# A change to a kernel

A Trainium2 kernel in raw Bass. Each change is traced through the code before it is run; then its result is given, and at the end why.

## The inputs

The reference program's inputs, by name, type and shape:

~~~text
x: float32 [16, 112, 256]
ctx_1024: float32 [16, 375, 256]
fside_BxSxS2_0: float32 [16, 112, 375]
mask_BxSxS2_ik1: int32 [16, 112, 375]
g_xattn: float32 [1]
g_ffn: float32 [1]
L0_xattn_wq_k: float32 [256, 256]
L0_xattn_wq_b: float32 [256]
L0_xattn_wk_k: float32 [256, 256]
L0_xattn_wk_b: float32 [256]
L0_xattn_wv_k: float32 [256, 256]
L0_xattn_wv_b: float32 [256]
L0_xattn_wo_k: float32 [256, 256]
L0_xattn_wo_b: float32 [256]
L0_ffn_norm_weight: float32 [256]
L0_ffn_router_w: float32 [8, 256]
L0_ffn_sw1: float32 [256, 1024]
L0_ffn_sb1: float32 [1024]
L0_ffn_sw2: float32 [1024, 256]
L0_ffn_sb2: float32 [256]
L0_ffn_ew1: float32 [8, 256, 1024]
L0_ffn_eb1: float32 [8, 1024]
L0_ffn_ew2: float32 [8, 1024, 256]
L0_ffn_eb2: float32 [8, 256]
~~~

## The kernel

This version passes the check below. Parts that the changes do not touch are left out, as marked.

~~~python
from contextlib import ExitStack
import concourse.bass as bass
from concourse import mybir
F32, F16, I32 = mybir.dt.float32, mybir.dt.float16, mybir.dt.int32
ALU = mybir.AluOpType
ACT = mybir.ActivationFunctionType
AX = mybir.AxisListType
P = 128
B, S, D = 16, 112, 256
S2, H = 375, 16
DH = D // H
T = B * S
NT = T // P
NTP = 8
KC = 3
KP = S2 // KC
ND = D // P
E, F = 8, 1024
NF = F // P
W2_CUTS = 4
TILE = 256
ST = T // TILE
RT = (2 * T + E * (TILE - 1)) // TILE
ZEROS = B - 4
ZT = -(-(RT + 2) // ZEROS)
ROWS = ZT * ZEROS * TILE
assert ROWS >= (RT + 2) * TILE
RW = 2 * D + 4
YPAD = 4
YROWS = YPAD + 2 * T
SMALLS = 10
PROBS = 8
BIAS_TILES = 2
LEAD = 4
QB = 4
QC = B // QB
Q_TILES = [range(-(-c * QB * S // P), -(-(c + 1) * QB * S // P)) for c in range(QC)]
FIRST, OTHERS = slice(0, Q_TILES[0].stop), slice(Q_TILES[0].stop, NT)
W_ORDER = (1, 0, 2, 3)
HI, LO = 0, 1
PASSES = ((HI, HI), (HI, LO), (LO, HI))
QUAD = 4
ORDER = [h + d for h in range(0, H, 2 * QUAD) for d in (0, 2, 4, 6, 1, 3, 5, 7)]
SLOT = 64
STACK = 3 * DH
PAIR = SLOT + STACK
AT = 2 * QUAD
S2P = KC * P
BACK = 2
LN_EPS, RMS_EPS = 1e-5, 1e-8
BIG = 3.0e38
DOUBLES = NT // 2
PJ_FROM = 11
def flamingo_block(nc, x, ctx, gp, mask, g_xattn, g_ffn, wq, bq, wk, bk, wv, bv, wo, bo, nw, router,
                   sw1, sb1, sw2, sb2, ew1, eb1, ew2, eb2, out):
    x_rows = x.rearrange("b s d -> (b s) d")
    out_rows = out.rearrange("b s d -> (b s) d")
    k_scratch = nc.dram_tensor("k_scratch", (B, H, STACK, S2), F16, kind="Internal").ap()
    q_scratch = nc.dram_tensor("q_scratch", (H, STACK, T), F16, kind="Internal").ap()
    x_sent = nc.dram_tensor("x_sent", (ROWS, RW), F16, kind="Internal").ap()
    y_back = nc.dram_tensor("y_back", (YROWS, D), F32, kind="Internal").ap()
    with ExitStack() as st:
        def sb(name, shape, dt):
            return st.enter_context(nc.sbuf_tensor(name, shape, dt))
        def sem(name):
            return st.enter_context(nc.semaphore(name))
        x_sb = sb("x_sb", [P, NT, D], F32)
        xnT = sb("xnT", [P, 2, ND, T], F16)
        oT = xnT
        x2T = xnT
        qT_all = sb("qT", [P, max(2 * ND * T, NT * RW)], F16)
        qT = qT_all[:, 0:2 * ND * T].rearrange("p (a b t) -> p a b t", a=2, b=ND)
        xpair = qT_all[:, 0:NT * RW].rearrange("p (i c) -> p i c", i=NT)
        xwords = qT_all[:, 0:NT * RW].bitcast(F32).rearrange("p (i c) -> p i c", i=NT)[:, :, D:D + 2]
        arena = sb("arena", [P, H // 2 * T // 2], F32)
        QW = 2 * H * P // 2
        qb_words = arena[:, 0:QW]
        qb = qb_words.bitcast(F16).rearrange("p (a j e t) -> p a j e t", a=2, j=H // 2, e=2)
        probsT = arena[0:KP, QW:QW + AT * KC * S].rearrange("p (n c q) -> p n c q", n=AT, c=KC)
        hid32 = arena[:, 0:NF * TILE].rearrange("p (f n) -> p f n", f=NF)
        hid = arena[:, NF * TILE:2 * NF * TILE].bitcast(F16).rearrange("p (a f n) -> p a f n", a=2, f=NF)
        back = arena[:, 0:NT * 2 * D].rearrange("p (i c d) -> p i c d", i=NT, c=2)
        ARENA, XN2 = H // 2 * T // 2, H // 2 * T // 2 - 9 * D
        assert XN2 >= QW + AT * KC * S and (NT - 9) * D <= QW
        xn2 = [arena[:, at:at + D] for at in ((XN2 + i * D) % ARENA for i in range(NT))]
        kst_all = sb("kst", [P, H * S2], F16)
        kst = kst_all[:, :].rearrange("p (a j k) -> p a j k", a=2, j=H // 2)
        kT = sb("kT", [P, 2, ND, S2], F16)
        ctx_in = sb("ctx_in", [KP, 2, KC, D], F32)
        ctx_pair = sb("ctx_pair", [KP, 2, KC, D], F16)
        ctxT = sb("ctxT", [P, 2, ND, S2P], F16)
        mask_in = sb("mask_in", [S, 2, S2], I32)
        neg = sb("neg", [S, 2, S2], F32)
# ... lines 94 to 97 left out
        XT = 2 * ND * TILE
        xT = probs_all[:, :].bitcast(F16)[:, 0:2 * XT]
        negmax = sb("negmax", [S, 2, H], F32)
        rowsum = sb("rowsum", [S, 2, H], F32)
        rinv = sb("rinv", [S, H], F32)
        rrow = sb("rrow", [S, H, DH], F32)
        rT = sb("rT", [P, ND, S], F32)
        o32 = sb("o32", [P, ND, S], F32)
        wpair = sb("wpair", [P, 4, 2, ND, D], F16)
        bcol_in = sb("bcol_in", [4, P], F32)
        bcol = sb("bcol", [P, 4], F32)
        BV_ROWS = (0, 32)
        bv_in = sb("bv_in", [BV_ROWS[1] + 1, D], F32)
        bv_high = sb("bv_high", [BV_ROWS[1] + 1, D], F16)
        bv_rows = sb("bv_rows", [P, D], F16)
        bv_ones = sb("bv_ones", [P, P], F16)
        bo_bc = sb("bo_bc", [P, D], F32)
        nw_bc = sb("nw_bc", [P, D], F32)
        b1 = sb("b1", [P, NF, E + 1], F32)
        sb2_bc = sb("sb2_bc", [P, D], F32)
        b2_bc = kst_all[:, :].bitcast(F32)[:, 0:E * D].rearrange("p (e d) -> p e d", e=E)
        r_in = sb("r_in", [E, D], F32)
        routerT = sb("routerT", [P, 2, ND, E], F16)
        gates = sb("gates", [P, 2], F32)
        ident = sb("ident", [P, P], F32)
        ident16 = sb("ident16", [P, P], F16)
        tri = sb("tri", [P, P], F16)
        ones16 = sb("ones16", [P, P], F16)
        stats = sb("stats", [P, NT, 6], F32)
        mv = sb("mv", [P, NT, 2], F32)
        nrm = sb("nrm", [P, 8, NT], F32)
        rt = sb("rt", [P, 6, NT, E], F32)
        order = sb("order", [P, E], F32)
        before = sb("before", [P, 2, NTP + NT, E], F32)
        top = sb("top", [P, 10, NT], F32)
        count16 = sb("count16", [P, 3, NT, E], F16)
        est = sb("est", [P, 6, E + E], F32)
        est_i = sb("est_i", [P, 2, E], I32)
        tile_of = sb("tile_of", [P, E + 2], I32)
        token_row = sb("token_row", [P, NT], I32)
        words_in = sb("words_in", [P, TILE // P, RW - 2 * D], F16)
        words = words_in[:, :, :].bitcast(F32)
        dest = sb("dest", [P, TILE // P], I32)
        slots = sb("slots", [P, 2, NT], I32)
        w1s = sb("w1s", [P, ND, F], F32)
        w2s = sb("w2s", [P, NF, D], F32)
        wstage = w2s[:, :, :].rearrange("p (n c) d -> p n c d", n=4)
        b1_in = w1s[0:E + 1, 0]
        w1 = sb("w1", [P, 2, 2, ND, F], F16)
        w2 = sb("w2", [P, 2, 2, NF, D], F16)
        PAD = 2 * DH
        values_pad = [w[0:KP, 1].rearrange("p a n c -> p (a n c)").bitcast(F32)[:, 0:KC * (H + 1) * PAD].rearrange(
            "p (c n) -> p c n", c=KC) for w in (w1, w2)]
        xn = w1[:, 0].rearrange("p a c f -> p (a c f)").bitcast(F32).rearrange("p (i d) -> p i d", d=D)
        NX = 2 * ND * F // 2 // D
        y_sb = sb("y_sb", [P, TILE // P, D], F32)
        zero = y_sb[:, :, :].rearrange("p a d -> p (a d)").bitcast(F16)
        ps = st.enter_context(nc.psum_tensor("ps", [P, 8, 512], F32))
        SC, PT, OB, PR = (0, 1), (2, 3), (4, 5), (6, 7)
        PJ = (4, 6, 7)
        in_x, in_w = [sem(f"in_x{n}") for n in range(QC)], [sem(f"in_wa{n}") for n in range(4)]
        in_small, in_bias = sem("in_small"), sem("in_bias")
        in_ctx = [sem(f"in_ctx{p}") for p in range(2)]
        in_mask = [sem(f"in_mask{p}") for p in range(2)]
        in_gp = [sem(f"in_gp{p}") for p in range(2)]
        consts = sem("consts")
        dve_step, act_step = sem("dve_step"), sem("act_step")
        dve_ask, act_ask, act_gave = sem("dve_ask"), sem("act_ask"), sem("act_gave")
        w_hi, w_lo = sem("w_hi"), sem("w_lo")
        small_T, small_out = sem("small_T"), sem("small_out")
        xn_made, xn_T, xn_hi, xn_lo = sem("xn_made"), sem("xn_T"), sem("xn_hi"), sem("xn_lo")
        q_mm, q_hi, q_lo = sem("q_mm"), sem("q_hi"), sem("q_lo")
        q_out = [sem(f"q_out{c}") for c in range(QC)]
        q_in = [sem(f"q_in{p}") for p in range(2)]
        bo_made, resid = sem("bo_made"), sem("resid")
        neg_made, bias_rows, ctx_pad = sem("neg_made"), sem("bias_rows"), sem("ctx_pad")
        ctx_hi, ctx_lo = sem("ctx_hi"), sem("ctx_lo")
        prep_mm, prep_act, prep_lo = sem("prep_mm"), sem("prep_act"), sem("prep_lo")
# ... lines 176 to 195 left out
        w1_hi, w1_lo, w2_hi, w2_lo = sem("w1_hi"), sem("w1_lo"), sem("w2_hi"), sem("w2_lo")
        xT_in, words_sent = sem("xT_in"), sem("words_sent")
        h_mm, h_relu, h_hi, h_split = sem("h_mm"), sem("h_relu"), sem("h_hi"), sem("h_split")
        y_mm, y_made, y_out = sem("y_mm"), sem("y_made"), sem("y_out")
# ... lines 200 to 203 left out
        SC_FREE, PROBS_FREE, PT_FREE, AT_FREE, O_FREE, Y_FREE = 2, PROBS, 2, 2, 2, 16 * TILE // P
        def bank(n, rows, cols):
            return ps[0:rows, n, 0:cols]
        POOL_HEADS = (2, 6, 8, 12)
        NPOOL, NDVE = len(POOL_HEADS), H - len(POOL_HEADS)
        def by_pool(n):
            return sum(m <= n for m in POOL_HEADS)
        def by_dve(n):
            return n + 1 - by_pool(n)
        CTX0, CTX1, GP, KEYS0, KEYS1, VALUES2, VALUES01 = range(7)
        def prep_bank(p, use):
            return PR[(p + use) % 2]
        def turned_ctx(k, at):
            return ps[:, at, 0:KC * P].bitcast(F16).rearrange("p (a c n) -> p a c n", a=2, c=KC)
        def turned_sums(at):
            return ps[:, at, 256:256 + ND * S].rearrange("p (c q) -> p c q", c=ND)
        @block.sync
        def _(sp):
            w_of = (wq, wk, wv, wo)
            def load_x(n):
                tiles = slice(Q_TILES[n].start, Q_TILES[n].stop)
                rows = slice(tiles.start * P, tiles.stop * P)
                sp.dma_start(x_sb[:, tiles], x_rows[rows].rearrange("(i p) d -> p i d", p=P)).then_inc(in_x[n], 16)
            def load_attention_weights(n):
                sp.dma_start(wstage[:, n], w_of[n].rearrange("(c p) n -> p c n", p=P)).then_inc(in_w[n], 16)
            def load_context(b, p):
                sp.dma_start(ctx_in[:, p], ctx[bass.ds(b, 1)].rearrange("a (c p) d -> p (a c) d", p=KP)).then_inc(in_ctx[p], 16)
            def load_mask(b, p):
                sp.dma_start(mask_in[:, p], mask[bass.ds(b, 1)].rearrange("a q k -> q (a k)")).then_inc(in_mask[p], 16)
            def load_group_prob(b, p):
                sp.dma_start(gp_in[:, p], gp[bass.ds(b, 1)].rearrange("a q k -> q (a k)")).then_inc(in_gp[p], 16)
            load_x(0)
            load_attention_weights(W_ORDER[0])
# ... lines 237 to 260 left out
            def store_keys(b, m):
                high, low = sp.compute_val(7 * b + 1 + KEYS0 + m), sp.compute_val(2 * b + 1 + m)
                rows = k_scratch[bass.ds(b, 1), m * H // ND:(m + 1) * H // ND].rearrange("a h (d n) k -> (a h d) n k", n=3)
                sp.wait_ge(in_x[0], 16)
                sp.wait_ge(prep_act, high)
                sp.dma_start(rows[:, 0:2], kT[:, HI, m].unsqueeze(1).to_broadcast([P, 2, S2])).then_inc(k_out[m], 16)
                sp.wait_ge(in_x[0], 16)
                sp.wait_ge(prep_lo, low)
                sp.dma_start(rows[:, 2], kT[:, LO, m]).then_inc(k_out[m], 16)
            def stack_keys(b, p, m):
                stored = sp.compute_val(32 * b + 32)
                sp.wait_ge(in_x[0], 16)
                sp.wait_ge(k_out[m], stored)
                heads = k_scratch[bass.ds(b, 1), m * H // ND:(m + 1) * H // ND].rearrange("a h r k -> (a h) r k")
                for par in range(2):
                    lo, pairs = par * SLOT, slice(m * H // 2 // ND, (m + 1) * H // 2 // ND)
                    sp.dma_start(kst[lo:lo + STACK, p, pairs], heads.rearrange("(j e) r k -> e r j k", e=2)[par]
                                 ).then_inc(k_in[p][m], 16)
            def load_up(e):
                if e > 0:
                    sp.wait_ge(w1_lo, e + 1)
                sp.dma_start(w1s[:, :, :], ew1[e].rearrange("(c p) f -> p c f", p=P)).then_inc(in_w1, 16)
            def load_down(e):
                if e > 0:
                    sp.wait_ge(w2_lo, 1 + W2_CUTS * e)
                sp.dma_start(w2s[:, :, :], ew2[e].rearrange("(c p) d -> p c d", p=P)).then_inc(in_w2, 16)
            def store_queries(c):
                cols = slice(c * QB * S, (c + 1) * QB * S)
                for m in range(ND):
                    rows = q_scratch[m * H // ND:(m + 1) * H // ND, :, cols].rearrange("h (d n) t -> (h d) n t", n=3)
                    sp.wait_ge(q_hi, ND * c + m + 1)
                    sp.dma_start(rows[:, 0:3:2], qT[:, HI, m, cols].unsqueeze(1).to_broadcast([P, 2, QB * S])).then_inc(q_out[c], 16)
                    sp.wait_ge(q_lo, ND * c + m + 1)
                    sp.dma_start(rows[:, 1], qT[:, LO, m, cols]).then_inc(q_out[c], 16)
            def load_queries(b, p):
                for par in range(2):
                    sp.dma_start(qb[par * SLOT:par * SLOT + STACK, p, :, par, 0:S],
                                 q_scratch[:, :, bass.ds(b * S, S)].rearrange("(j e) r t -> e r j t", e=2)[par]).then_inc(q_in[p], 16)
            store_queries(0)
            for m in range(ND):
# ... lines 301 to 307 left out
            def send_zeros(t):
                sp.dma_start(x_sent[bass.ds(t * ZT * TILE, ZT * TILE)].rearrange("(a p) c -> p a c", p=P),
                             zero[:, 0:RW].unsqueeze(1).to_broadcast([P, ZT * TILE // P, RW])).then_inc(z_done, 16)
            def next_context(t, p):
                next_t = sp.compute_val(t + 1)
                sp.wait_ge(in_x[0], 16)
                sp.wait_ge(ctx_lo, next_t)
                load_context(t + 2, p)
            def next_mask(t, p):
                next_t = sp.compute_val(t + 1)
                sp.wait_ge(in_x[0], 16)
                sp.wait_ge(neg_made, next_t)
                load_mask(t + 2, p)
# ... lines 321 to 340 left out
                if isinstance(t, int) and t + 1 < QC:
                    store_queries(t + 1)
                if isinstance(t, int) and t + 1 == QC:
                    sp.wait_ge(small_T, 2)
                    sp.dma_start(w1s[:, :, :], sw1.rearrange("(c p) f -> p c f", p=P)).then_inc(in_w1, 16)
                if isinstance(t, int) and t == QC:
                    sp.wait_ge(w_lo, 4)
                    sp.dma_start(w2s[:, :, :], sw2.rearrange("(c p) d -> p c d", p=P)).then_inc(in_w2, 16)
                if more and not (isinstance(t, int) and t < 2):
                    send_zeros(t - 2)
            next_context(0, 0)
            next_mask(0, 0)
            for t in range(QC + 1):
                step(t, t % 2)
            for c in range(2, QC):
                sp.wait_ge(q_out[c], 64)
            with sp.Fori(QC // 2, B // 2 - 2) as i:
                step(2 * i + 1, 1)
                step(2 * i + 2, 0)
            send_zeros(B - 5)
            step(B - 3, 1, False)
            step(B - 2, 0, False)
            sp.wait_ge(w1_lo, 1)
            sp.wait_ge(w2_lo, 1)
            load_up(0)
            load_down(0)
            sp.wait_ge(av_made, H // QUAD * B + AT_FREE)
            sp.dma_start(b2_bc, eb2.partition_broadcast(P)).then_inc(in_b2, 16)
            load_up(1)
            load_down(1)
            def load_turned(r):
                to = sp.compute_val((r & 1) * XT)
                sp.dma_start_transpose(xT[:, bass.ds(to, XT)].rearrange("p (k n) -> p k n", n=TILE),
                                       x_sent[bass.ds(r * TILE, TILE), 0:2 * D]).then_inc(xT_in, 16)
            def load_words(r):
                sp.dma_start(words_in[:, :, :], x_sent[bass.ds(r * TILE, TILE), 2 * D:RW].rearrange("(a p) c -> p a c", p=P)).then_inc(words_sent, 16)
            sp.wait_ge(scattered, 16 * 2 * NT)
            load_turned(0)
            load_words(0)
            sp.wait_ge(xT_in, 16)
            load_turned(1)
            sp.wait_ge(tiles_made, 1)
            end = sp.value_load(tile_of[0:1, 0:1], min_val=0, max_val=RT)
            for e in range(E):
                first = end
                if e + 2 < E:
                    load_up(e + 2)
                    load_down(e + 2)
                end = sp.value_load(tile_of[0:1, e + 1:e + 2], min_val=e + 1, max_val=RT)
                with sp.Fori(first, end) as r:
                    used, landed, named = sp.compute_val(NF * r + NF * (ST + 1)), sp.compute_val(16 * r + 32), sp.compute_val(2 * r + 1)
                    sp.wait_ge(in_x[0], 16)
                    sp.wait_ge(h_mm, used)
                    sp.wait_ge(in_x[0], 16)
                    sp.wait_ge(xT_in, landed)
                    load_turned(r + 2)
                    sp.wait_ge(in_x[0], 16)
                    sp.wait_ge(dest_cmp, named)
                    load_words(r + 1)
            turned, sent = sp.compute_val(end * 16 + 32), sp.compute_val(end * 16 + 16)
            sp.wait_ge(in_x[0], 16)
            sp.wait_ge(xT_in, turned)
            sp.wait_ge(in_x[0], 16)
            sp.wait_ge(words_sent, sent)
            done = sp.compute_val(end * Y_FREE + Y_FREE)
            sp.wait_ge(in_x[0], 16)
            sp.wait_ge(y_out, done)
            for n in range(NT // BACK):
                sp.dma_start(back[:, n * BACK:(n + 1) * BACK].rearrange("p i c d -> p i (c d)"),
                             y_back[YPAD + n * BACK * 2 * P:YPAD + (n + 1) * BACK * 2 * P].rearrange("(i p c) d -> p i (c d)", p=P, c=2)
                             ).then_inc(back_in[n], 16)
            for n in range(NT // BACK):
                sp.wait_ge(mixed, (n + 1) * BACK)
                rows, tiles = slice(n * BACK * P, (n + 1) * BACK * P), slice(n * BACK, (n + 1) * BACK)
                sp.dma_start(out_rows[rows].rearrange("(i p) d -> p i d", p=P), x_sb[:, tiles]).then_inc(out_done, 16)
            sp.wait_ge(out_done, 16 * NT // BACK)
        @block.gpsimd
        def _(pool):
            pool.memset(ident[:, :], 0.0).then_inc(consts, 1)
            pool.wait_ge(consts, 1)
            pool.affine_select(out=ident[:, :], in_=ident[:, :], compare_op=ALU.not_equal, fill=1.0,
                               base=0, pattern=[[-1, P]], channel_multiplier=1).then_inc(consts, 1)
            pool.wait_ge(consts, 2)
            pool.tensor_copy(ident16[:, :], ident[:, :]).then_inc(consts, 1)
            pool.memset(ones16[:, :], 1.0).then_inc(consts, 1)
            pool.wait_ge(consts, 4)
            for w in (w1, w2):
                pool.memset(w[:, 1].rearrange("p a n c -> p (a n c)").bitcast(F32), 0.0).then_inc(pad_zero, 1)
            pool.wait_ge(pad_zero, 2)
            pool.memset(kst_all[32:64].bitcast(F32), 0.0).then_inc(gap_zero, 1)
            pool.wait_ge(gap_zero, 1)
            pool.memset(qb_words, 0.0).then_inc(gap_zero, 1)
            pool.memset(ctxT[:, :, :, S2:S2P], 0.0).then_inc(ctx_pad, 1)
            pool.memset(bv_rows[:, :], 0.0).then_inc(bias_rows, 1)
            pool.memset(bv_ones[:, :], 0.0).then_inc(bias_rows, 1)
            pool.wait_ge(bias_rows, 2)
            for n, row in enumerate(BV_ROWS):
                pool.memset(bv_ones[row:row + 1], 1.0).then_inc(bias_rows, 1)
                pool.wait_ge(bias_rows, n + 3)
            def make_neg(b, p, n):
                loaded = pool.compute_val(16 * n)
                pool.wait_ge(consts, 4)
                pool.wait_ge(in_mask[p], loaded)
                pool.tensor_scalar(neg[:, p], mask_in[:, p], 1.0e9, -1.0e9, ALU.mult, ALU.add).then_inc(neg_made, 1)
            def context_high(b, p, n, turned, chunks):
                loaded = pool.compute_val(16 * n)
                pool.wait_ge(consts, 4)
                pool.wait_ge(in_ctx[p], loaded)
                if turned is not None:
                    pool.wait_ge(prep_mm, turned)
                pool.tensor_copy(ctx_pair[:, HI, chunks], ctx_in[:, p, chunks]).then_inc(ctx_hi, chunks.stop - chunks.start)
            def context_low(b, p):
                now = pool.compute_val(KC * b + KC)
                pool.wait_ge(consts, 4)
                pool.wait_ge(ctx_hi, now)
                pool.tensor_tensor(ctx_pair[:, LO], ctx_in[:, p], ctx_pair[:, HI], ALU.subtract).then_inc(ctx_lo, 1)
            context_high(0, 0, 1, None, slice(0, KC))
            context_low(0, 0)
            make_neg(0, 0, 1)
            context_high(1, 1, 1, 2 + CTX1, slice(0, KC))
            context_low(1, 1)
            pool.memset(zero, 0.0).then_inc(sent_zero, 1)
            pool.wait_ge(sent_zero, 1)
            for a in range(TILE // P):
                pool.dma_start(y_back[2 * a:2 * a + 2], y_sb[0:2, 0]).then_inc(y_out, 16)
            pool.memset(tri[:, :], 0.0).then_inc(consts, 1)
            pool.wait_ge(consts, 5)
            pool.affine_select(out=tri[:, :], in_=tri[:, :], compare_op=ALU.is_ge, fill=1.0,
                               base=0, pattern=[[-1, P]], channel_multiplier=1).then_inc(consts, 1)
# ... lines 470 to 475 left out
            def times_group_prob(t, n, p, loaded=None):
                now = pool.compute_val(H * t + n + 1)
                pool.wait_ge(consts, 4)
                if loaded is not None:
                    loaded = pool.compute_val(16 * loaded)
                    pool.wait_ge(in_gp[p], loaded)
                pool.wait_ge(exp_made, now)
                pool.tensor_tensor(probs[:, n % PROBS], probs[:, n % PROBS], gp_in[:, p], ALU.mult).then_inc(gp_times, 1)
            def spread_inverse(t):
                now = pool.compute_val(t + 1)
                pool.wait_ge(consts, 4)
                pool.wait_ge(ri_made, now)
                if not (isinstance(t, int) and t == 0):
                    turned = pool.compute_val(t)
                    pool.wait_ge(rT_mm, turned)
                pool.tensor_copy(rrow[:, :, :], rinv[:, :].unsqueeze(2).to_broadcast([S, H, DH])).then_inc(rr_made, 1)
            def split_out(t):
                read, now = pool.compute_val(t + 1 + O_FREE), pool.compute_val(t + 1)
                cols = bass.ds(t * S, S)
                pool.wait_ge(consts, 4)
                pool.wait_ge(o_read, read)
                pool.tensor_copy(oT[:, HI, :, cols], o32[:, :, :]).then_inc(oT_hi, 1)
                pool.wait_ge(consts, 4)
                pool.wait_ge(oT_hi, now)
                pool.tensor_tensor(oT[:, LO, :, cols], o32[:, :, :], oT[:, HI, :, cols], ALU.subtract).then_inc(oT_lo, 1)
            SPLIT_FROM, W_CUTS = B - 5, 4
# ... lines 502 to 523 left out
            def add_out_bias(n):
                if n == 0:
                    pool.wait_ge(bo_made, 1)
                    pool.wait_ge(xn_made, NT)
                if n * BIAS_TILES < NT:
                    tiles = slice(n * BIAS_TILES, min((n + 1) * BIAS_TILES, NT))
                    pool.tensor_tensor(x_sb[:, tiles], x_sb[:, tiles],
                                       bo_bc[:, :].unsqueeze(1).to_broadcast([P, tiles.stop - tiles.start, D]), ALU.add).then_inc(resid, 1)
# ... lines 532 to 561 left out
            def split_down(n, p):
                pool.wait_ge(in_w2, 16 * n + 16)
                for k in range(W2_CUTS):
                    cut = slice(k * NF // W2_CUTS, (k + 1) * NF // W2_CUTS)
                    pool.tensor_copy(w2[:, p, HI, cut], w2s[:, cut]).then_inc(w2_hi, 1)
                    pool.wait_ge(w2_hi, 2 + W2_CUTS * (n - 1) + k)
                    pool.tensor_tensor(w2[:, p, LO, cut], w2s[:, cut], w2[:, p, HI, cut], ALU.subtract).then_inc(w2_lo, 1)
# ... lines 569 to 582 left out
            for i in range(NT):
                for j in range(2):
                    pool.indirect_dma_start(x_sent[:, :], bass.IndirectOffsetOnAxis(ap=slots[:, j, i:i + 1], axis=0),
                                            xpair[:, i], None).then_inc(scattered, 16)
            pool.wait_ge(h_split, NF // 2 * (ST - 2))
            split_down(1, 1)
            pool.wait_ge(tiles_made, 1)
            for e in range(E):
# ... lines 591 to 597 left out
                with pool.Fori(first, end) as r:
                    made = pool.compute_val(2 * r + 2 * ST + 4)
                    pool.wait_ge(consts, 4)
                    pool.wait_ge(y_made, made)
                    for a in range(TILE // P):
                        pool.indirect_dma_start(y_back[:, :], bass.IndirectOffsetOnAxis(ap=dest[:, a:a + 1], axis=0),
                                                y_sb[:, a], None).then_inc(y_out, 16)
        @block.scalar
        def _(act):
            def weights_high(n):
                act.wait_ge(in_w[n], 16)
                act.activation(wpair[:, n, HI], wstage[:, n], ACT.Copy, scale=0.25 if n == 0 else 1.0).then_inc(w_hi, 1)
            def turned_high(tiles):
                for i in tiles:
                    act.wait_ge(xn_T, i + 1)
                    act.activation(xnT[:, HI, :, i * P:(i + 1) * P], bank(i % 4, P, D).rearrange("p (c t) -> p c t", c=ND),
                                   ACT.Copy).then_inc(xn_hi, 1)
            def queries_high(c):
                for m in range(ND):
                    act.wait_ge(q_mm, ND * c + m + 1)
                    act.activation(qT[:, HI, m, c * QB * S:(c + 1) * QB * S], bank(OB[m], P, QB * S), ACT.Identity,
                                   bias=bcol[:, m:m + 1]).then_inc(q_hi, 1)
# ... lines 620 to 645 left out
            def head_columns(p, first, end):
                return values_pad[p][:, first:end, 0:H * PAD].rearrange("p c (h e) -> p c h e", h=H)[:, :, :, DH:PAD]
            def take_sums(t, at):
                act.wait_ge(rT_mm, t + 1)
                act.wait_ge(o_read, t + O_FREE)
                act.activation(rT[:, :, :], turned_sums(at), ACT.Copy).then_inc(rT_made, 1)
# ... lines 652 to 686 left out
            def copy_probs(t, n):
                act.wait_ge(pt_made, 16 * t + n + 1 + PROBS_FREE)
                act.wait_ge(av_made, H // QUAD * t + n // QUAD - 1 + AT_FREE)
                act.activation(probsT[:, n % AT], bank(PT[n % 2], KP, KC * S).rearrange("p (c q) -> p c q", c=KC), ACT.Copy).then_inc(pt_copied, 1)
            PIECES = {4: KEYS0, 6: KEYS1, 10: VALUES2, 14: VALUES01}
# ... lines 692 to 716 left out
            def center(tiles):
                for i in tiles:
                    act.wait_ge(x2_mean, i + 1)
                    act.activation(xn2[i], x_sb[:, i], ACT.Identity, bias=mv[:, i, 0:1], scale=-1.0).then_inc(n2_centered, 1)
            def normal_high(i):
                act.wait_ge(n2_made, i + 1)
                act.activation(xpair[:, i, 0:D], xn2[i], ACT.Copy, scale=nrm[:, 2, i:i + 1]).then_inc(n2_hi[0], 1)
            def turned(j):
                act.wait_ge(n2_T, 2 * j + 2)
                act.activation(x2T[:, :, :, 2 * j * P:2 * (j + 1) * P].rearrange("p a c t -> p (a c) t"),
                               ps[:, j % 4].bitcast(F16).rearrange("p (c t) -> p c t", t=2 * P), ACT.Copy).then_inc(n2_Ts, 1)
            act.activation(nrm[:, 5, FIRST], nrm[:, 2, FIRST], ACT.Sqrt)
            center(range(2 * (H - PJ_FROM) - 4))
# ... lines 730 to 740 left out
            def split_high(n, p):
                act.wait_ge(in_w1, 16 * n + 16)
                act.activation(w1[:, p, HI], w1s[:, :, :], ACT.Copy).then_inc(w1_hi, 1)
            def activate(i, e):
                for f in range(NF):
                    act.wait_ge(h_mm, NF * i + (f | 1) + 1)
                    act.activation(hid32[:, f], ps[:, f // 2 % 4, f % 2 * TILE:(f % 2 + 1) * TILE], ACT.Relu,
                                   bias=b1[:, f, e:e + 1]).then_inc(h_relu, 1)
                    if f % 2 == 1:
                        two = slice(f - 1, f + 1)
                        act.wait_ge(h_relu, NF * i + f + 1)
                        act.activation(hid[:, HI, two], hid32[:, two], ACT.Copy).then_inc(h_hi, 1)
# ... lines 753 to 769 left out
        def _(pe):
# ... lines 771 to 773 left out
            def turn_x(tiles):
                for i in tiles:
                    pe.wait_ge(xn_made, i + 1)
                    if i >= 4:
                        pe.wait_ge(xn_lo, i - 3)
                    for c in range(ND):
                        mm = pe.transpose(ps[:, i % 4, c * P:(c + 1) * P], xn[:, i % NX, c * P:(c + 1) * P], ident[:, :])
                    mm.then_inc(xn_T, 1)
            def queries(c):
                pe.wait_ge(w_lo, 2)
                pe.wait_ge(xn_hi, Q_TILES[c].stop)
                pe.wait_ge(xn_lo, Q_TILES[c].stop)
                for m in range(ND):
                    if c > 0:
                        pe.wait_ge(q_lo, ND * (c - 1) + m + 1)
                    parts = [(w, a, k) for k in range(ND) for w, a in PASSES]
                    for j, (w, a, k) in enumerate(parts):
                        mm = pe.matmul(bank(OB[m], P, QB * S), wpair[:, 0, w, k, m * P:(m + 1) * P],
                                       xnT[:, a, k, c * QB * S:(c + 1) * QB * S], start=(j == 0), stop=(j == len(parts) - 1))
                    mm.then_inc(q_mm, 1)
# ... lines 794 to 804 left out
                for a in range(2):
                    mm = pe.transpose(turned_ctx(k, at)[:, a, third, 0:KP], ctx_pair[:, a, third, k * P:(k + 1) * P], ident16[0:KP, 0:KP])
                if third == KC - 1:
                    mm.then_inc(prep_mm, 1)
            def keys(b, m, part, p, third):
                if third == 0:
                    if m == 0 and part == 0:
                        pe.wait_ge(prep_act, 7 * b + 1 + CTX1)
                    elif m == 1 and part == 0:
                        pe.wait_ge(prep_act, 7 * b + 1 + GP)
                    if part == 0 and isinstance(b, int) and b == 0 and m == 0:
                        pe.wait_ge(w_lo, 1)
                        pe.wait_ge(prep_act, 2 + CTX1)
                w, a = PASSES[third]
                mm = pe.matmul(bank(prep_bank(p, KEYS0 + m), P, S2), wpair[:, 1, w, part, m * P:(m + 1) * P], ctxT[:, a, part, 0:S2],
                               start=(part == 0 and third == 0), stop=(part == 1 and third == 2))
                if part == 1 and third == 2:
                    mm.then_inc(prep_mm, 1)
            def turn_gp(t, p, n, third):
                if third == 0:
                    pe.wait_ge(in_gp[p], 16 * n)
                    if isinstance(t, int) and t == B - 1:
                        pe.wait_ge(prep_act, 7 * t + 1 + VALUES01)
                    else:
                        pe.wait_ge(prep_act, 7 * t + 8 + CTX0)
                mm = pe.transpose(ps[0:KP, prep_bank(1 - p, GP), third * S:(third + 1) * S], gp_in[:, p, third * KP:(third + 1) * KP],
                                  ident[0:S, 0:S])
                if third == KC - 1:
                    mm.then_inc(prep_mm, 1)
            def vals(b, c, part, p, third):
                if part == 0 and third == 0:
                    if c == 2:
                        pe.wait_ge(prep_lo, 2 * b + 1)
                        if isinstance(b, int) and b == 0:
                            pe.wait_ge(w_lo, 5)
                            pe.wait_ge(ctx_pad, 1)
                    elif c == 0:
                        pe.wait_ge(prep_lo, 2 * b + 2)
                to = ps[:, prep_bank(p, VALUES2 if c == 2 else VALUES01), c % 2 * D:c % 2 * D + D]
                if part == 0 and third == 0:
                    pe.matmul(to, bv_ones[:, :], bv_rows[:, :], start=True, stop=False)
                a, w = PASSES[third]
                mm = pe.matmul(to, ctxT[:, a, part, c * KP:c * KP + P], wpair[:, 2, w, part], start=False, stop=(part == 1 and third == 2))
                if part == 1 and third == 2 and c > 0:
                    mm.then_inc(prep_mm, 1)
            def context_whole(b, k, p):
                for third in range(KC):
                    turn_ctx(b, k, p, third)
            def keys_whole(b, p):
                for m in range(ND):
                    for part in range(2):
                        for third in range(KC):
                            keys(b, m, part, p, third)
            def values_whole(b, p):
                for c in (2, 0, 1):
                    for part in range(2):
                        for third in range(KC):
                            vals(b, c, part, p, third)
            def group_prob_whole(t, p, n):
                for third in range(KC):
                    turn_gp(t, p, n, third)
            def turn_sums(t, at):
                pe.wait_ge(rr_made, t + 1 + O_FREE)
                for c in range(ND):
                    mm = pe.transpose(turned_sums(at)[:, c], rrow[:, c * H // ND:(c + 1) * H // ND].rearrange("q h d -> q (h d)"),
                                      ident[0:S, 0:S])
                mm.then_inc(rT_mm, 1)
            def scores(t, n, p, loaded=None):
                h = ORDER[n]
                if n % (H // ND) == 0:
                    pe.wait_ge(k_in[p][n // (H // ND)], loaded)
                if n == 0:
                    pe.wait_ge(q_in[p], loaded)
                pe.wait_ge(sc_read, 16 * t + n + 1)
                pe.matmul(bank(SC[n % 2], P, S2), qb[0:PAIR, p, h // 2, h % 2], kst[0:PAIR, p, h // 2], start=True, stop=True).then_inc(sc_made, 1)
# ... lines 880 to 1004 left out
            def route(i):
                pe.wait_ge(n2_Ts, i // 2 + 1)
                parts = [(a, w, k) for k in range(ND) for a in range(2) for w in range(2)]
                for j, (a, w, k) in enumerate(parts):
                    mm = pe.matmul(ps[:, PR[1], P + i * E:P + (i + 1) * E], x2T[:, a, k, i * P:(i + 1) * P], routerT[:, w, k],
                                   start=(j == 0), stop=(j == len(parts) - 1))
                mm.then_inc(rl_mm, 1)
            def turn_normal(i):
                pe.wait_ge(n2_hi[i % 2], i // 2 + 1)
                pe.wait_ge(n2_lo, i + 1)
                if i >= 8 and i % 2 == 0:
                    pe.wait_ge(n2_Ts, i // 2 - 3)
                to = ps[:, i // 2 % 4].bitcast(F16).rearrange("p (c t) -> p c t", t=2 * P)
                for c in range(2 * ND):
                    mm = pe.transpose(to[:, c, i % 2 * P:(i % 2 + 1) * P], xpair[:, i, c * P:(c + 1) * P], ident16[:, :])
                mm.then_inc(n2_T, 1)
            def hidden(p, rows, columns=range(NF)):
                for f in columns:
                    parts = [(w, a, k) for k in range(ND) for w, a in PASSES]
                    for j, (w, a, k) in enumerate(parts):
                        mm = pe.matmul(ps[:, f // 2 % 4, f % 2 * TILE:(f % 2 + 1) * TILE], w1[:, p, w, k, f * P:(f + 1) * P],
                                       rows(a, k), start=(j == 0), stop=(j == len(parts) - 1))
                    mm.then_inc(h_mm, 1)
            def shared_rows(i):
                return lambda a, k: x2T[:, a, k, bass.ds(i * TILE, TILE)]
            for i in range(NT):
                turn_normal(i)
# ... lines 1032 to 1039 left out
            def results(i, p):
                halves = range(TILE // P)
                for f in range(NF):
                    if f % 2 == 0:
# ... lines 1044 to 1052 left out
            def shared_tile(i):
                hidden(0, shared_rows(i))
                results(i, 0)
            def rank_pairs():
                pe.wait_ge(consts, 6)
                pe.wait_ge(cnt_made, 1)
                rk = bank(PR[1], P, NT * E)
                pe.matmul(rk, tri[:, :], count16[:, 0].rearrange("p i e -> p (i e)"), start=True, stop=False)
                pe.matmul(rk, ones16[:, :], count16[:, 1].rearrange("p i e -> p (i e)"), start=False, stop=True).then_inc(rank_mm, 1)
                pe.matmul(ps[:, PR[1], NT * E:(NT + 1) * E], ones16[:, :], count16[:, 2, 0], start=True, stop=True).then_inc(rank_mm, 1)
# ... lines 1063 to 1071 left out
            for e in range(E):
# ... lines 1073 to 1076 left out
                with pe.Fori(first, end) as r:
                    at = [pe.compute_val((r & 1) * XT + j * TILE) for j in range(2 * ND)]
                    turned = pe.compute_val(16 * r + 16)
                    pe.wait_ge(consts, 3)
                    pe.wait_ge(xT_in, turned)
                    hidden(p, lambda a, k: xT[:, bass.ds(at[a * ND + k], TILE)])
                    pe.wait_ge(w2_lo, 1 + W2_CUTS * (e + 1))
                    results(r + ST, p)
        @block.vector
        def _(dve):
            steps = [0]
            def then(ins):
                steps[0] += 1
                ins.then_inc(dve_step, 1)
                dve.wait_ge(dve_step, steps[0])
            def inverse_root(gave, some):
                dve.wait_ge(act_gave, gave)
                then(dve.reciprocal(nrm[:, 3, some], nrm[:, 1, some]))
                then(dve.tensor_tensor(nrm[:, 3, some], nrm[:, 3, some], nrm[:, 0, some], ALU.mult))
                then(dve.tensor_tensor(nrm[:, 3, some], nrm[:, 3, some], nrm[:, 1, some], ALU.add))
                then(dve.tensor_scalar(nrm[:, 3, some], nrm[:, 3, some], 0.5, None, ALU.mult))
                then(dve.reciprocal(nrm[:, 2, some], nrm[:, 3, some]))
            def take_stats(tiles):
                for i in tiles:
                    last = dve.bn_stats(stats[:, i], x_sb[:, i])
                then(last)
                for i in tiles:
                    last = dve.bn_aggr(mv[:, i], stats[:, i])
                then(last)
# ... lines 1106 to 1108 left out
            def weights_low(n):
                dve.wait_ge(w_hi, W_ORDER.index(n) + 1)
                if n == 0:
                    dve.scalar_tensor_tensor(wpair[:, 0, LO], wstage[:, 0], 0.25, wpair[:, 0, HI], ALU.mult, ALU.subtract).then_inc(w_lo, 1)
                else:
                    dve.tensor_tensor(wpair[:, n, LO], wstage[:, n], wpair[:, n, HI], ALU.subtract).then_inc(w_lo, 1)
            def norm_x(tiles):
                for i in tiles:
                    if i >= NX:
                        dve.wait_ge(xn_T, i - NX + 1)
                    dve.tensor_scalar(xn[:, i % NX], x_sb[:, i], mv[:, i, 0:1], nrm[:, 2, i:i + 1], ALU.subtract, ALU.mult).then_inc(xn_made, 1)
            def turned_low(tiles):
                for i in tiles:
                    dve.wait_ge(xn_hi, i + 1)
                    cols = slice(i * P, (i + 1) * P)
                    dve.tensor_tensor(xnT[:, LO, :, cols], bank(i % 4, P, D).rearrange("p (c t) -> p c t", c=ND),
                                      xnT[:, HI, :, cols], ALU.subtract).then_inc(xn_lo, 1)
            def queries_low(c):
                for m in range(ND):
                    dve.wait_ge(q_hi, ND * c + m + 1)
                    cols = slice(c * QB * S, (c + 1) * QB * S)
                    dve.scalar_tensor_tensor(qT[:, LO, m, cols], bank(OB[m], P, QB * S), bcol[:, m:m + 1], qT[:, HI, m, cols],
                                             ALU.add, ALU.subtract).then_inc(q_lo, 1)
            def keys_low(b, m, p):
                dve.wait_ge(prep_act, 7 * b + 1 + KEYS0 + m)
                dve.scalar_tensor_tensor(kT[:, LO, m], bank(prep_bank(p, KEYS0 + m), P, S2), bcol[:, 2 + m:3 + m], kT[:, HI, m],
                                         ALU.add, ALU.subtract).then_inc(prep_lo, 1)
# ... lines 1136 to 1169 left out
            def mask_scores(t, n, p):
                if n == 0:
                    dve.wait_ge(neg_made, t + 1)
                head = dve.compute_val(16 * t + n + 1)
                dve.wait_ge(neg_made, 1)
                dve.wait_ge(sc_made, head)
                dve.wait_ge(pt_made, head)
                dve.tensor_tensor_reduce(probs[:, n % PROBS], bank(SC[n % 2], S, S2), neg[:, p], -1.0, BIG, ALU.add, ALU.min,
                                         negmax[:, p, n:n + 1]).then_inc(sc_read, 1)
            def weigh(t, n, p):
                dve.wait_ge(pt_made, 16 * t + n + 1 + PROBS_FREE)
                dve.wait_ge(av_made, H // QUAD * t + n // QUAD - 1 + AT_FREE)
                if n == 0:
                    if isinstance(t, int) and t == B - 1:
                        dve.wait_ge(prep_act, 7 * B + 1)
                    else:
                        dve.wait_ge(prep_act, 7 * t + 8 + GP)
                dve.tensor_tensor(probsT[:, n % AT], bank(PT[n % 2], KP, KC * S).rearrange("p (c q) -> p c q", c=KC),
                                  gpT[:, p], ALU.mult).then_inc(pt_read, 1)
            def invert_sums(t, p):
                dve.wait_ge(exp_made, 16 * t + 16)
                if not (isinstance(t, int) and t == 0):
                    dve.wait_ge(rr_made, t + O_FREE)
                dve.reciprocal(rinv[:, :], rowsum[:, p]).then_inc(ri_made, 1)
            def divide(t, p):
                dve.wait_ge(av_made, H // QUAD * (t + 1) + AT_FREE)
                dve.wait_ge(rT_made, t + 1)
                if not (isinstance(t, int) and t == 0):
                    dve.wait_ge(oT_lo, t)
                dve.tensor_tensor(o32[:, :, :], bank(OB[p], P, ND * S).rearrange("p (c q) -> p c q", c=ND), rT[:, :, :],
                                  ALU.mult).then_inc(o_read, 1)
            for n in range(LEAD):
                mask_scores(0, n, 0)
            def tile_stats(i):
                dve.wait_ge(x2_made, i + 1)
                dve.bn_stats(stats[:, i], x_sb[:, i]).then_inc(x2_stats, 1)
            def tile_mean(i):
                dve.wait_ge(x2_stats, i + 1)
                dve.bn_aggr(mv[:, i], stats[:, i]).then_inc(x2_mean, 1)
            def take_projection(i):
                dve.wait_ge(pj_mm, i + 1)
                if i == 0:
                    dve.wait_ge(resid, -(-NT // BIAS_TILES))
                dve.scalar_tensor_tensor(x_sb[:, i], bank(PJ[i % 3], P, D), gates[:, 0:1], x_sb[:, i], ALU.mult, ALU.add).then_inc(x2_made, 1)
                if i >= 1:
                    tile_stats(i - 1)
                if i >= 2:
                    tile_mean(i - 2)
# ... lines 1218 to 1242 left out
            def negative_root():
                dve.wait_ge(x2_mean, NT)
                then(dve.tensor_scalar(nrm[:, 4], mv[:, :, 1], LN_EPS, 0.25 * RMS_EPS, ALU.add, ALU.mult))
                dve.scalar_tensor_tensor(nrm[:, 0], mv[:, :, 1], 0.25, nrm[:, 4], ALU.mult, ALU.add).then_inc(dve_ask, 1)
                dve.wait_ge(act_gave, 4)
                then(dve.reciprocal(nrm[:, 3], nrm[:, 1]))
                then(dve.tensor_tensor(nrm[:, 3], nrm[:, 3], nrm[:, 0], ALU.mult))
                then(dve.scalar_tensor_tensor(nrm[:, 3], nrm[:, 3], -1.0, nrm[:, 1], ALU.mult, ALU.subtract))
                dve.reciprocal(nrm[:, 2], nrm[:, 3]).then_inc(root_made, 1)
# ... lines 1252 to 1257 left out
            def normal_high(i):
                dve.wait_ge(n2_made, i + 1)
                dve.tensor_scalar(xpair[:, i, 0:D], xn2[i], nrm[:, 2, i:i + 1], None, ALU.mult).then_inc(n2_hi[1], 1)
            def normal_low(i):
                dve.wait_ge(n2_hi[i % 2], i // 2 + 1)
                dve.scalar_tensor_tensor(xpair[:, i, D:2 * D], xn2[i], nrm[:, 2, i:i + 1], xpair[:, i, 0:D],
                                         ALU.mult, ALU.subtract).then_inc(n2_lo, 1)
# ... lines 1265 to 1270 left out
            def spread(col):
                return col.unsqueeze(2).to_broadcast([P, NT, E])
            def choose(src, n):
                then(dve.tensor_reduce(top[:, n], src, AX.X, ALU.max))
                then(dve.tensor_tensor(rt[:, 3], src, spread(top[:, n]), ALU.is_equal))
                then(dve.tensor_tensor(rt[:, 3], rt[:, 3], order[:, :].unsqueeze(1).to_broadcast([P, NT, E]), ALU.mult))
                then(dve.tensor_reduce(top[:, 2 + n], rt[:, 3], AX.X, ALU.max))
                then(dve.tensor_tensor(rt[:, n], rt[:, 3], spread(top[:, 2 + n]), ALU.is_equal))
            def running(buf, n, pad, steps):
                for k in range(steps):
                    src, to = buf(k % 2), buf((k + 1) % 2)
                    then(dve.tensor_tensor(to[:, pad:pad + n], src[:, pad:pad + n], src[:, pad - 2 ** k:pad - 2 ** k + n], ALU.add))
            def choose_experts():
                dve.wait_ge(rl_mm, NT)
                dve.wait_ge(sum_zero, E + 3)
                choose(logit, 0)
                then(dve.scalar_tensor_tensor(rt[:, 2], rt[:, 0], -BIG, logit, ALU.mult, ALU.add))
                choose(rt[:, 2], 1)
                then(dve.tensor_tensor(before[:, 0, NTP:NTP + NT], rt[:, 0], rt[:, 1], ALU.add))
                then(dve.tensor_copy(count16[:, 0], before[:, 0, NTP:NTP + NT]))
                running(lambda k: before[:, k], NT, NTP, 4)
                then(dve.tensor_copy(count16[:, 1], before[:, 0, NTP - 1:NTP - 1 + NT]))
                dve.tensor_copy(count16[:, 2, 0], before[:, 0, NTP + NT - 1]).then_inc(cnt_made, 1)
                dve.tensor_copy(xwords[:, :, 1], top[:, 2]).then_inc(word_made, 1)
            def place_pairs():
                dve.wait_ge(rank_mm, 2)
                then(dve.tensor_scalar(est_i[:, 0, :], ps[:, PR[1], NT * E:(NT + 1) * E], 1.0, float(TILE - 1), ALU.max, ALU.add))
                then(dve.tensor_scalar(est_i[:, 1, :], est_i[:, 0, :], TILE.bit_length() - 1, None, ALU.arith_shift_right))
                then(dve.tensor_copy(est[:, 0, E:2 * E], est_i[:, 1, :]))
                running(lambda k: est[:, k], E, E, 3)
                dve.tensor_copy(tile_of[:, 0:E + 1], est[:, 1, E - 1:2 * E]).then_inc(tiles_made, 1)
                then(dve.tensor_scalar(est[:, 4, 0:E], est[:, 1, E - 1:2 * E - 1], float(TILE), None, ALU.mult))
                then(dve.tensor_tensor(rt[:, 4], bank(PR[1], P, NT * E).rearrange("p (i e) -> p i e", e=E),
                                       est[:, 4, 0:E].unsqueeze(1).to_broadcast([P, NT, E]), ALU.add))
# ... lines 1305 to 1309 left out
            def split_hidden(i):
                for g in range(NF // 2):
                    two = slice(2 * g, 2 * g + 2)
                    dve.wait_ge(h_hi, (NF // 2) * i + g + 1)
                    dve.tensor_tensor(hid[:, LO, two], hid32[:, two], hid[:, HI, two], ALU.subtract).then_inc(h_split, 1)
            def split_up_low(n, p):
                dve.wait_ge(w1_hi, n + 1)
                dve.tensor_tensor(w1[:, p, LO], w1s[:, :, :], w1[:, p, HI], ALU.subtract).then_inc(w1_lo, 1)
            def add_shared(i):
                two = bass.ds(2 * i, 2)
                dve.tensor_tensor(x_sb[:, two], x_sb[:, two], sb2_bc[:, :].unsqueeze(1).to_broadcast([P, 2, D]), ALU.add).then_inc(sb2_added, 1)
                dve.wait_ge(sb2_added, i + 1)
                for a in range(TILE // P):
                    dve.wait_ge(y_mm, 2 * i + a + 1)
                    row = bass.ds(2 * i + a, 1)
                    dve.scalar_tensor_tensor(x_sb[:, row].rearrange("p a d -> p (a d)"), ps[:, 4 + a, 0:D], gates[:, 1:2],
                                             x_sb[:, row].rearrange("p a d -> p (a d)"), ALU.mult, ALU.add).then_inc(y_made, 1)
            def weigh_pairs():
                dve.wait_ge(act_gave, 5)
                then(dve.tensor_scalar(top[:, 6:8], top[:, 6:8], 1.0, None, ALU.add))
                then(dve.reciprocal(top[:, 6:8], top[:, 6:8]))
                then(dve.tensor_tensor(top[:, 8], top[:, 6], top[:, 7], ALU.add))
                then(dve.tensor_scalar(top[:, 8], top[:, 8], 1e-6, None, ALU.add))
                then(dve.reciprocal(top[:, 9], top[:, 8]))
                then(dve.tensor_scalar(top[:, 9], top[:, 9], gates[:, 1:2], None, ALU.mult))
                then(dve.tensor_tensor(top[:, 6:8], top[:, 6:8], top[:, 9].unsqueeze(1).to_broadcast([P, 2, NT]), ALU.mult))
# ... lines 1336 to 1353 left out
            for e in range(E):
# ... lines 1355 to 1358 left out
                with dve.Fori(first, end) as r:
                    split_hidden(r + ST)
                    dve.wait_ge(words_sent, 16 * r + 16)
                    dve.wait_ge(y_out, r * Y_FREE + Y_FREE)
                    dve.scalar_tensor_tensor(dest[:, :], words[:, :, 1], float(E - e), words[:, :, 0], ALU.not_equal, ALU.add).then_inc(dest_cmp, 1)
                    dve.wait_ge(dest_cmp, 2 * r + 1)
                    dve.tensor_scalar(dest[:, 1:2], dest[:, 1:2], 2.0, None, ALU.max).then_inc(dest_cmp, 1)
                    for a in range(TILE // P):
                        dve.wait_ge(y_mm, 2 * r + 2 * ST + a + 1)
                        dve.tensor_tensor(y_sb[:, a], ps[:, 4 + a, 0:D], b2_bc[:, e], ALU.add).then_inc(y_made, 1)
# ... lines 1369 to 1373 left out
_INS = ['x', 'ctx_1024', 'fside_BxSxS2_0', 'mask_BxSxS2_ik1', 'g_xattn', 'g_ffn', 'L0_xattn_wq_k', 'L0_xattn_wq_b',
# ... lines 1375 to 1377 left out
_OUTS = [((B, S, D), 'float32')]
def kernel(**inputs):
# ... lines 1380 to 1385 left out
    for name in _INS:
        a = _np.ascontiguousarray(inputs[name])
        arrays[f"in_{name}_dram"] = a
        args.append(nc.dram_tensor(f"in_{name}_dram", a.shape, _mybir.dt.from_np(a.dtype), kind="ExternalInput").ap())
    for i, (shape, dtype) in enumerate(_OUTS):
        dt = _mybir.dt.from_np(_np.dtype(dtype))
        args.append(nc.dram_tensor(f"out_{i}_dram", shape, dt, kind="ExternalOutput").ap())
# ... lines 1393 to 1397 left out
~~~

## The check

Each version is built for the chip and then run in the instruction-level simulator with its race detector on. The run must end, and the outputs must be finite and agree with the reference within bounds. A version can fail by a data race, a semaphore race, a deadlock, NaN or inf, wrong values, a read of memory that it has not written, or a refusal by the build. The simulator fills memory that was never written with NaN and refuses most reads of bytes that still belong to an earlier tile.

## Change 1, to the kernel above

~~~diff
--- before.py
+++ after.py
@@ -25,7 +25,9 @@
 ZT = -(-(RT + 2) // ZEROS)
 ROWS = ZT * ZEROS * TILE
 assert ROWS >= (RT + 2) * TILE
-RW = 2 * D + 4
+WORDS = 4
+LINE = 32
+RW = -(-(2 * D + WORDS) // LINE) * LINE
 YPAD = 4
 YROWS = YPAD + 2 * T
 SMALLS = 10
@@ -135,7 +137,7 @@
         est_i = sb("est_i", [P, 2, E], I32)
         tile_of = sb("tile_of", [P, E + 2], I32)
         token_row = sb("token_row", [P, NT], I32)
-        words_in = sb("words_in", [P, TILE // P, RW - 2 * D], F16)
+        words_in = sb("words_in", [P, TILE // P, WORDS], F16)
         words = words_in[:, :, :].bitcast(F32)
         dest = sb("dest", [P, TILE // P], I32)
         slots = sb("slots", [P, 2, NT], I32)
@@ -373,7 +375,7 @@
                 sp.dma_start_transpose(xT[:, bass.ds(to, XT)].rearrange("p (k n) -> p k n", n=TILE),
                                        x_sent[bass.ds(r * TILE, TILE), 0:2 * D]).then_inc(xT_in, 16)
             def load_words(r):
-                sp.dma_start(words_in[:, :, :], x_sent[bass.ds(r * TILE, TILE), 2 * D:RW].rearrange("(a p) c -> p a c", p=P)).then_inc(words_sent, 16)
+                sp.dma_start(words_in[:, :, :], x_sent[bass.ds(r * TILE, TILE), 2 * D:2 * D + WORDS].rearrange("(a p) c -> p a c", p=P)).then_inc(words_sent, 16)
             sp.wait_ge(scattered, 16 * 2 * NT)
             load_turned(0)
             load_words(0)
@@ -431,6 +433,7 @@
             pool.wait_ge(gap_zero, 1)
             pool.memset(qb_words, 0.0).then_inc(gap_zero, 1)
             pool.memset(ctxT[:, :, :, S2:S2P], 0.0).then_inc(ctx_pad, 1)
+            pool.memset(qT_all[:, 2 * ND * T:], 0.0).then_inc(ctx_pad, 1)
             pool.memset(bv_rows[:, :], 0.0).then_inc(bias_rows, 1)
             pool.memset(bv_ones[:, :], 0.0).then_inc(bias_rows, 1)
             pool.wait_ge(bias_rows, 2)
@@ -837,7 +840,7 @@
                         pe.wait_ge(prep_lo, 2 * b + 1)
                         if isinstance(b, int) and b == 0:
                             pe.wait_ge(w_lo, 5)
-                            pe.wait_ge(ctx_pad, 1)
+                            pe.wait_ge(ctx_pad, 2)
                     elif c == 0:
                         pe.wait_ge(prep_lo, 2 * b + 2)
                 to = ps[:, prep_bank(p, VALUES2 if c == 2 else VALUES01), c % 2 * D:c % 2 * D + D]
~~~

### Trace

1. The diff in order.
 - Constants: `WORDS = 4`, `LINE = 32`, and `RW` rounded up to a multiple of 32. This reaches `x_sent`, `qT_all`, `xpair`, `xwords`, `send_zeros`, the scatter and the loads.
 - `words_in` takes `WORDS` as its last extent.
 - `load_words` reads columns `2 * D:2 * D + WORDS`.
 - Pool gains `memset(qT_all[:, 2 * ND * T:], 0.0)`, which increments `ctx_pad`.
 - PE's wait on `ctx_pad` goes from 1 to 2.

2. Sizes. 2D + 4 = 516, which rounds up to 17 * 32 = 544, so `RW` was 516 and is 544. T = 1792 and NT = 14, so 2 * ND * T = 7168. NT * RW was 7224 and is 7616. `qT_all` therefore grows by 392 fp16, or 784 bytes per partition. Summing the printed tensors, with probs, gp_in and gpT estimated from their use, gives about 197 KiB against roughly 208 KiB usable. Space has more than 5 KiB to spare.

3. Do the views still split? `xpair` is 14 rows of 544. `xwords` bitcasts 7616 fp16 to 3808 fp32, 272 per row, and takes columns 256 and 257, which are fp16 columns 512 to 515. `load_words` reads 512:516 into `words_in` [128, 2, 4], so source and destination shapes match. `words` bitcasts to two fp32 per row, as `dest` needs.

4. Zero rows. RT = 5624 // 256 = 21, ZT = 2, ROWS = 6144. `send_zeros` takes `zero[:, 0:RW]`, where `zero` has 2 * 256 * 2 = 1024 fp16 columns, so 544 fit. Trips t = 0 through 11 cover rows 0 to 6143 over the full width.

5. The scatter sends all 544 columns of `xpair[:, i]`. Who writes the pad columns 516 to 543? For i = 0 they are `qT_all` 516 to 543, in HI. For i = 6 they are 3780 to 3807, in LO. For i = 12 they are 7044 to 7071, still below 7168. `queries_high` and `queries_low` cover all four column groups for both m, so every column below 7168 is written, with finite query values. For i = 13 the row is 7072 to 7615: normals to 7583, words 7584 to 7587, pad 7588 to 7615. That pad lies past the query area, and only the new memset writes it, over 7168 to 7615. No byte of the scatter is unwritten.

6. Can the memset land over the normals of tile 13? Tile 13 is odd, so VectorE writes its high half at 7072 to 7327 and its low half at 7328 to 7583, then the second of its two words, `xwords[:, :, 1]`. PE's `pe.wait_ge(ctx_pad, 2)` stands before the first batch's value matmuls. Those increment `prep_mm`, and `prep_act` follows it in `prep_piece`, which is partly left out. VectorE waits for `prep_act` at 7 * b + 1 + KEYS0 + m in later batches, well before the routing stage. The memset is thus ordered ahead of those writes; with the old value 1 it would not have been named by the wait.

7. Pool's own order: the Trainium skill's GPSIMD reference says consecutive Pool instructions are not a barrier between its cores. The memset's neighbours touch `ctxT` and `bv_rows`, which are disjoint bytes. The far later scatter is behind data from VectorE (`place_pairs`, partly left out, makes the slots), which itself follows step 6's chain.

8. `ctx_pad` as a semaphore: exactly two printed increments, both on Pool, none behind a wait depending on PE. The wait for 2 needs both, so no different subset can satisfy it, and no cycle arises. Another wait on it in the omitted lines cannot be seen.

9. Stale query values as scatter sources: is reading them ordered after their writers and safe against readers? ACT's high write increments `q_hi`, which VectorE awaits before its low write. VectorE's later semaphore chain leads to Pool's slots. Reads by `store_queries` do not conflict with reads. The pads go only into `x_sent` columns 516 to 543, which neither `load_turned` (0:512) nor `load_words` (512:516) takes.

10. Legality. The memset is fp16 in SBUF on Pool at an even byte address. The transpose source keeps 256 rows by 512 columns of 2-byte data, with row pitch 1088 bytes. The destination inside `probs_all` keeps its offsets, and 784 bytes moves its base only as the allocator places it. The former `qT_all` size of 14448 bytes was not a multiple of 32, while 15232 is, so the DMA page's 32-byte requirement is not made worse there.

11. Weighing: the riskiest new access is the scatter of tile 13's pad, closed by the memset over 7168 to 7615 and by `pe.wait_ge(ctx_pad, 2)`. No fault was found in shapes, counts or ordering. The remaining doubt is in the omitted lines. The forecast is a pass.

Verdict before the run: it passes the check (chance of passing: 90 in 100).

### Result

The version passed the check. It also gave the right result on a Trainium2 chip.

## Why change 1 passed

A near version read memory that it had not written, or went out of bounds:

~~~text
RuntimeError: Attempt to read data for sbuf tensor qT (id: 8) accessed memory that's partially uninitialized
~~~

From that version to this one:

~~~diff
--- before.py
+++ after.py
@@ -434,4 +434,5 @@
             pool.memset(qb_words, 0.0).then_inc(gap_zero, 1)
             pool.memset(ctxT[:, :, :, S2:S2P], 0.0).then_inc(ctx_pad, 1)
+            pool.memset(qT_all[:, 2 * ND * T:], 0.0).then_inc(ctx_pad, 1)
             pool.memset(bv_rows[:, :], 0.0).then_inc(bias_rows, 1)
             pool.memset(bv_ones[:, :], 0.0).then_inc(bias_rows, 1)
@@ -840,5 +841,5 @@
                         if isinstance(b, int) and b == 0:
                             pe.wait_ge(w_lo, 5)
-                            pe.wait_ge(ctx_pad, 1)
+                            pe.wait_ge(ctx_pad, 2)
                     elif c == 0:
                         pe.wait_ge(prep_lo, 2 * b + 2)
~~~

The riskiest place is the tail of `qT_all`. `RW` rises from 516 to 544, so tile 13's row of `xpair` is columns 7072 to 7615. Its normals end at 7583 and its words at 7587, leaving pad 7588 to 7615. The query area ends at `2 * ND * T` = 7168, so no query write reaches that pad, yet the scatter sends the whole of `xpair[:, i]`. Pads of tiles 0 to 12 end at 7071 and hold finite query values.

The passing version writes the tail first: `pool.memset(qT_all[:, 2 * ND * T:], 0.0).then_inc(ctx_pad, 1)`. The near version lacks that line, and its message names `qT` as partially uninitialized; the reader is likely the scatter of tile 13, since the message names no instruction. The rule that a read of unwritten bytes fails comes from the check.

The memset also covers columns that later hold tile 13's normals and words, so order matters. `pe.wait_ge(ctx_pad, 2)` needs both increments before the first value matmuls; their `prep_mm`, then `prep_act` (in partly omitted code), precede those writes. The wait at 1 with two increments was not run. The pads are harmless: `load_turned` takes columns 0 to 511 and `load_words` 512 to 515.

The trace in hindsight. The forecast was right. Step 5 decided it: it found that the last row's pad, 7588 to 7615, has only the new memset as writer, and the near version's message bears this out. Step 6 closed the order of the memset against VectorE's later writes. Recounted: 544, 7616, 784 bytes, 6144 rows, 1088 bytes pitch and about 197 KiB all hold. Step 6 rested on `prep_piece`, which it calls partly left out though no line of it is printed, and step 7 on the partly omitted `place_pairs`; step 2 estimated `probs`, `gp_in` and `gpT`. The pass settles, for the simulator, the doubts over space and the omitted ordering; the reported chip run gave the right result for this version.

To carry over. When a row is padded in a buffer that overlays an older one, compare each row's pad with the columns that the older use writes, especially the last row's, and check that any fill of the tail is ordered before the data written there.
